# A change to a kernel

A Trainium2 kernel in raw Bass. Each change is traced through the code before it is run; then its result is given, and at the end why.

## The inputs

From the reference program:

~~~python
kernel_name = 'mk_conv_seq_d2_conv_nchw256_r2_6fe9de'
~~~

The reference program's inputs, by name, type and shape:

~~~text
x: float32 [8, 128, 32, 32]
L0_conv_norm_w: float32 [128]
L0_conv_norm_b: float32 [128]
L0_conv_wq: float32 [128, 128]
L0_conv_bq: float32 [128]
L0_conv_wk: float32 [128, 128]
L0_conv_bk: float32 [128]
L0_conv_wv: float32 [128, 128]
L0_conv_bv: float32 [128]
L0_conv_wp: float32 [128, 128]
L0_conv_bp: float32 [128]
L1_conv_w1: float32 [49, 32]
L1_conv_b1: float32 [32]
L1_conv_w2: float32 [32, 3]
L1_conv_b2: float32 [3]
L1_conv_wr: float32 [128, 128]
~~~

## The kernel

This version passes the check below. Parts that the changes do not touch are left out, as marked.

~~~python
from contextlib import ExitStack
import numpy as np
import concourse.bass as bass
from concourse import mybir
F32 = mybir.dt.float32
F32R = mybir.dt.float32r
ALU = mybir.AluOpType
ACT = mybir.ActivationFunctionType
AX = mybir.AxisListType
B, C, SIDE = 8, 128, 32
N = SIDE * SIDE
P = 128
HALF = 512
TILES = N // P
GROUPS = 16
GN_EPS = 1e-6
SCALE = float(C) ** -0.5
TAPS = 7
NK = TAPS * TAPS
KEPS = 1e-8
NZ = 7
CH = 16 * NZ
NF = (NK + 1) // 2
UA = 2 * CH + 2 * NF
UB = 4 * NZ
UR = UA + TILES * UB
UO = CH
def ana_cols(t):
    def pair(k):
        return 2 * UA + UB * (2 * k + 1)
    own = min(t, TILES - 1 - t)
    start = sum(pair(k) for k in range(own))
    width = UA + UB * (own + 1)
    if t < TILES // 2:
        return start, width, UO
    return start + UA + UB * own, width, UO - UB * (own + 1)
FIRST, LAST = TILES // 2 - 1, TILES - 1
UW = sum(2 * UA + UB * (2 * k + 1) for k in range(TILES // 2))
TILE_ORDER = (FIRST, 0, 1, 2, 4, 5, 6, 7)
HID = 32
T_U1, T_U2, T_PR, T_EX, T_COS = 0, HALF, 2 * HALF, 2 * HALF + 2 * P, 2 * HALF + 2 * P + 2 * CH
T_END = T_COS + N
K_MID, K_LO, K_ROWS = 32, 64, 96
LO = 64
M_EYE, M_AVG, M_MASK, M_SEL = 0, P, 2 * P, 2 * P + 16
M_XY = M_SEL + K_ROWS
M_ONES = M_XY + 2
M_MEAN = M_ONES + NK
M_SELT = M_MEAN + 1
M_END = M_SELT + K_ROWS
ML_P2, ML_P = 0, 1
ML_ABS, ML_BIG = 3, 5
ML_TINY, ML_RB = 6, 7
ML_S, ML_A = 8, 10
ML_SQ, ML_N2, ML_NR = 12, 14, 15
ML_M, ML_D = 16, 17
ML_GE = 18
ML_SC, ML_SGN = 20, 22
ML_NN, ML_RN = 23, 24
ML_UV = 25
ML_LAM, ML_L2 = 27, 28
ML_E, ML_K, ML_RS = 29, 30, 31
ML_END = 32
GAM = 2 * NZ * CH
def parts(a):
    def rounded(v):
        bits = v.view(np.uint32)
        return ((bits + 0x7ff + ((bits >> 12) & 1)) & 0xfffff000).astype(np.uint32).view(np.float32)
    full = a.astype(np.float32)
    hi = rounded(full)
    return hi, rounded((full - hi).astype(np.float32))
def shape_tables():
    h = np.arange(SIDE)
    z = np.stack([f(2 * np.pi * u * h / SIDE) for u in (13, 14, 15) for f in (np.cos, np.sin)]
                 + [np.cos(np.pi * h)], 1)
    z /= np.linalg.norm(z, axis=0)
    u = np.arange(-SIDE // 2, SIDE // 2)
    dft = np.exp(-2j * np.pi * np.outer(u, h) / SIDE) / np.sqrt(SIDE)
    r = TAPS // 2
    d = np.stack([np.exp(-2j * np.pi * a * h / SIDE) for a in range(-r, r + 1)])
    o = []
    for a in range(-r, r + 1):
        wrapped = np.zeros((SIDE, SIDE))
        for row in range(SIDE):
            if not 0 <= row + a < SIDE:
                wrapped[row, (row + a) % SIDE] = 1
        o.append(z.T @ (dft.conj().T @ wrapped @ dft) @ z)
    o = np.stack(o)
    taps = [(a, b) for a in range(TAPS) for b in range(TAPS)]
    ana = np.zeros((P, UW))
    centre = taps[:NF]
    for t in range(TILES):
        start, _, at = ana_cols(t)
        over = start + UO - at
        own = start + UA + UB * t if t < TILES // 2 else start
        for hl in range(4):
            hh = 4 * t + hl
            for w in range(SIDE):
                row = hl * SIDE + w
                ana[row, over + w * NZ:over + (w + 1) * NZ] = z[hh]
                ph = np.array([2 * np.pi * ((a - r) * hh + (b - r) * w) / SIDE for a, b in centre])
                ana[row, over + 2 * CH:over + 2 * CH + NF] = np.cos(ph) / SIDE
                ana[row, over + 2 * CH + NF:over + UA] = -np.sin(ph) / SIDE
                ana[row, own + hl * NZ:own + (hl + 1) * NZ] = z[w]
    syn = np.zeros((P, T_END))
    for w in range(16):
        for q in range(NZ):
            syn[w * NZ + q, T_U1 + w:T_U1 + HALF:16] = -z[:, q]
            syn[w * NZ + q, T_U2 + w * SIDE:T_U2 + (w + 1) * SIDE] = -z[:, q]
    for c in range(2):
        for hl in range(16):
            for a in range(NZ):
                for q in range(NZ):
                    v = z[16 * c + hl, a]
                    syn[hl * NZ + q, T_PR + c * P + a * NZ + q] = v
                    for half in (0, LO):
                        syn[half + a * NZ + q, T_EX + c * CH + hl * NZ + q] = -v
    for third in (0, K_MID, K_LO):
        syn[third:third + NF, T_COS:T_COS + N] = \
            np.stack([np.outer(d[a], d[b]).real.ravel() for a, b in centre])
    g1 = np.stack([np.einsum("rs,w->swr", o[a], d[b]).real.reshape(NZ, -1) for a, b in taps])
    g1 = g1.reshape(NK, NZ, 2, CH).transpose(0, 2, 1, 3).reshape(NK, -1)
    g3 = np.stack([np.kron(o[a], o[b]).real for a, b in taps]).reshape(NK, -1)
    g = np.concatenate([g1, g3], 1)
    g = ((g + g[::-1]) / 2)[:NF]
    gam = np.zeros((K_ROWS, GAM + NK * NK))
    for third in (0, K_MID, K_LO):
        gam[third:third + NF] = g
    misc = np.zeros((P, M_END))
    misc[:, M_EYE:M_EYE + P] = np.eye(P)
    misc[:, M_AVG:M_AVG + P] = np.kron(np.eye(GROUPS), np.full((C // GROUPS,) * 2, GROUPS / C))
    for row in range(CH):
        misc[row, M_MASK + row // NZ] = 1
    for i, (a, b) in enumerate(taps):
        for third in (0, K_MID, K_LO):
            misc[i, M_SEL + third + min(i, NK - 1 - i)] = 1
            t = b * TAPS + a
            misc[i, M_SELT + third + min(t, NK - 1 - t)] = 1
        misc[i, M_XY:M_XY + 2] = (b - r, a - r)
    misc[:, M_ONES:M_ONES + NK] = 1
    misc[:, M_MEAN] = 1.0 / C
    ana_hi, ana_lo = parts(ana)
    syn_hi, syn_lo = parts(syn)
    gam_hi, gam_lo = parts(gam)
    syn_hi[K_MID:K_LO, T_COS:] = syn_lo[K_MID:K_LO, T_COS:]
    gam_hi[K_MID:K_LO] = gam_lo[K_MID:K_LO]
    return {"anah": ana_hi, "anal": ana_lo, "synh": syn_hi,
            "synl": np.ascontiguousarray(syn_lo[:, 0:T_COS]), "gam": gam_hi,
            "misc": misc.astype(np.float32)}
def attention_filter_kernel(nc, x, norm_w, norm_b, wq, bq, wk, bk, wv, bv, wp, bp, w1, b1, w2, b2,
                            wr, xt, anah, anal, synh, synl, gam, misc, out):
    x_v = x.rearrange("b c h w -> b c (h w)")
    out_v = out.rearrange("b c h w -> c b (h w)")
    with ExitStack() as ctx:
        def sb(name, shape, dt=F32):
            return ctx.enter_context(nc.sbuf_tensor(name, shape, dt))
        def sem(name):
            return ctx.enter_context(nc.semaphore(name))
        X = sb("X", [P, B * N])
        T = sb("T", [P, N])
        XTF = sb("XTF", [P, N])
        HNH, HNL = sb("HNH", [P, N], F32R), sb("HNL", [P, N], F32R)
        QH, QL = sb("QH", [P, N], F32R), sb("QL", [P, N], F32R)
        KH, KL = sb("KH", [P, N], F32R), sb("KL", [P, N], F32R)
        VH, VL = sb("VH", [P, TILES, P], F32R), sb("VL", [P, TILES, P], F32R)
        E = sb("E", [P, 4 * N])
        ETH = sb("ETH", [P, 2 * TILES * HALF], F32R)
        ETL = sb("ETL", [P, 2 * TILES * HALF], F32R)
        XTH, XTL = sb("XTH", [P, TILES, P], F32R), sb("XTL", [P, TILES, P], F32R)
        R = sb("R", [P, B * UR])
        ANH, ANL = sb("ANH", [P, UW], F32R), sb("ANL", [P, UW], F32R)
        MISC = sb("MISC", [P, M_END])
        WRAW = E[:, 0:5 * P].rearrange("p (i c) -> p i c", i=5)
        WT = E[:, 5 * P:9 * P].rearrange("p (i c) -> p i c", i=4)
        WPT = E[:, 9 * P:10 * P]
        WH, WL = sb("WH", [P, 4, P], F32R), sb("WL", [P, 4, P], F32R)
        VEC = sb("VEC", [P, 6])
        WVF = sb("WVF", [P, P])
        BQS, BVP = sb("BQS", [P, 1]), sb("BVP", [P, 1])
        BV = sb("BV", [P, B])
        STAT = sb("STAT", [P, 12])
        MV = sb("MV", [P, 2])
        GM, GD, GS = sb("GM", [P, 1]), sb("GD", [P, 1]), sb("GS", [P, 1])
        GA, GB = sb("GA", [P, 1]), sb("GB", [P, 1])
        GAO = sb("GAO", [P, 1])
        MINUS_HALF, ONE = sb("MINUS_HALF", [P, 1]), sb("ONE", [P, 1])
        PLUS_HALF = sb("PLUS_HALF", [P, 1])
        UNUSED = sb("UNUSED", [P, 1])
        NMX, RS, RI = sb("NMX", [P, 2]), sb("RS", [P, 4]), sb("RI", [P, 4])
        W1, B1, W2 = sb("W1", [NK, HID]), sb("B1", [HID, 1]), sb("W2", [HID, 3])
        B2 = sb("B2", [NK, 3])
        C25, W1S, HIDV = sb("C25", [NF, B]), sb("W1S", [NF, HID]), sb("HIDV", [HID, B])
        ML = sb("ML", [NK, ML_END, B])
        FR = R[:, :].rearrange("p (b u) -> p b u", b=B)[:, :, UO + 2 * CH:UO + UA]
        K = sb("K", [NK, B])
        K3 = sb("K3", [K_ROWS, 2 * B], F32R)
        PS = ctx.enter_context(nc.psum_tensor("PS", [P, 8 * HALF], F32))
        eye = MISC[:, M_EYE:M_EYE + P]
        avg = MISC[:, M_AVG:M_AVG + P]
        QI, KI, VI, RI_ = 0, 1, 2, 3
        def s_bank(t):
            return PS[:, (t % 2) * N:(t % 2 + 1) * N]
        def bank(i, n=HALF, parts=P):
            return PS[0:parts, i * HALF:i * HALF + n]
        ET_BANK, PV_BANK, MISC_BANK = 4, 6, 7
        K3_AT = 96
        GN1_AT, GN2_AT, GN3_AT, W1S_AT = 256, 288, 304, 320
        LAST_PV_BANK, LAST_U_BANK = 0, 1
        MIX_BANK = (5, 7)
        at = [0]
        def carve(n):
            a = at[0]
            at[0] += n
            return ETH[:, a:a + n], ETL[:, a:a + n]
        SYH, SYL = carve(T_END)
        RTH, RTL = carve(4 * P)
        V3 = carve(P)[0]
        VTH, VTL = carve(4 * P)
        GH, GL = carve(4 * CH)
        ZH, ZL = carve(N)
        KB = carve(P)[0]
        GAM3R, GAMR = carve(NK * NK)
        GAM3R, GAMR = GAM3R[0:K_ROWS, :], GAMR[0:K_ROWS, 0:GAM]
        KHAT, KX, ZF, GF = E[:, 0:N], E[:, N:2 * N], E[:, 2 * N:3 * N], E[:, 3 * N:3 * N + 4 * CH]
        RST = T[:, 0:4 * P]
        R3S = T[0:NK, 4 * P:5 * P]
        G3S = T[0:NK, 7 * P:8 * P]
        GC = T[0:CH, 5 * P:5 * P + B * 4 * NZ]
        G3C = E[0:NK, 3 * N + 4 * CH:3 * N + 4 * CH + B * NK]
        names = """
            d_x0 d_xs d_xt d_w d_w2 d_vec d_misc d_ana d_syn d_mlp d_gam d_out
            g_one g_zero p_wt v_wpt v_wt p_bvp v_bvp v_bqs a_wh v_wl p_w1s v_w1s a_root
            v_st p_gn1 p_gn2 v_gn g_gn v_t a_hh v_hl g_hl
            p_q a_qh v_ql p_k a_kh v_kl p_vf a_vh g_vl
            a_oh v_ol p_op p_bv v_bv v_gao
            p_s v_mx a_exp v_ri g_scl p_tr a_hi v_lo
            p_pv v_x1 g_x1 p_xt a_xh v_xl p_u a_ur
            v_m2 a_mag p_c25 v_c25 p_hid v_hid p_par v_ml v_n2 g_nr a_lam v_ex a_ex p_sum v_k
            p_k3 a_k3 v_k3 g_g3z p_g v_g
            g_rst p_rt a_rth v_rtl p_r3 a_r3 v_g3s p_v3 a_v3h v_v3l v_gf a_gh v_gl p_vt a_vth v_vtl
            a_kbh p_kh a_kh2 g_kx p_z v_z a_zh g_zl v_zl p_o v_o""".split()
        s = {n: sem(n) for n in names}
        block = ctx.enter_context(nc.Block())
        def passes(hi1, lo1, hi2, lo2):
            return ((hi1, hi2), (hi1, lo2), (lo1, hi2))
        def attention(run, eng):
            run(0, True, False, True)
            with eng.Fori(1, B - 1) as b:
                run(b, True, True, True)
            run(B - 1, True, True, False)
            run(B, False, True, False)
        def synthesis(first, step, eng):
            first()
            step(0, 3)
            with eng.Fori(1, B - 3) as i:
                step(i, 3)
            for i in range(B - 3, B):
                step(i, B - 1 - i)
        def xt_half(k):
            return XTF[:, k * HALF:(k + 1) * HALF].rearrange("p (j c) -> p j c", c=P)
        def is_later(n):
            return not isinstance(n, int) or n > 0
        @block.sync
        def _(sp):
            sp.dma_start(MISC[:], misc).then_inc(s["d_misc"], 16)
            for i, w in ((0, wq), (1, wk), (4, wr)):
                sp.dma_start(WRAW[:, i, :], w).then_inc(s["d_w"], 16)
            sp.wait_ge(s["d_vec"], 16 * 6)
            sp.dma_start(W1[:], w1).then_inc(s["d_mlp"], 16)
            sp.dma_start(B1[:], b1.rearrange("(c a) -> c a", a=1)).then_inc(s["d_mlp"], 16)
            sp.dma_start(W2[:], w2).then_inc(s["d_mlp"], 16)
            sp.dma_start(B2[:], b2.rearrange("(a c) -> a c", a=1).broadcast_to([NK, 3]))\
                .then_inc(s["d_mlp"], 16)
            sp.dma_start(XTF[:], xt[0]).then_inc(s["d_xt"], 16)
            for b in range(1, B):
                sp.dma_start(X[:, b * N:(b + 1) * N], x_v[b]).then_inc(s["d_xs"], 16)
            with sp.Fori(1, B) as b:
                sp.wait_ge(s["g_hl"], 2 * b)
                sp.dma_start(XTF[:], xt[bass.ds(b, 1), :, :].rearrange("a p n -> (a p) n"))\
                    .then_inc(s["d_xt"], 16)
            with sp.Fori(0, B - 1) as b:
                sp.wait_ge(s["v_o"], 2 * b + 2)
                sp.dma_start(out_v[:, bass.ds(b, 1), :], X[:, bass.ds(b * N, N)])\
                    .then_inc(s["d_out"], 16)
            for h in range(2):
                half = slice(h * HALF, (h + 1) * HALF)
                sp.wait_ge(s["v_o"], 2 * (B - 1) + h + 1)
                sp.dma_start(out_v[:, B - 1, half], X[:, (B - 1) * N + h * HALF:][:, 0:HALF])\
                    .then_inc(s["d_out"], 16)
            sp.wait_ge(s["d_out"], 16 * (B + 1))
        @block.tensor
        def _(pe):
            def mm(o, a, b_, start, stop):
                return pe.matmul(o, a, b_, start=start, stop=stop)
            pe.wait_ge(s["d_misc"], 16)
            def group_norm_mean(n, bk_):
                pe.wait_ge(s["v_st"], 3 * n + 3)
                mm(bank(bk_)[:, GN1_AT:GN1_AT + 1], avg, MV[:, 0:1], True, True)\
                    .then_inc(s["p_gn1"], 1)
            def group_norm_variance(n, bk_):
                pe.wait_ge(s["v_gn"], 6 * n + 2)
                mm(bank(bk_)[:, GN2_AT:GN2_AT + 1], avg, GD[:], True, True).then_inc(s["p_gn2"], 1)
            def unused(n):
                for _ in range(n):
                    mm(bank(ET_BANK + 1), avg, MISC[:, 0:HALF], True, True)
            unused(1)
            group_norm_mean(0, PV_BANK)
            pe.wait_ge(s["d_w"], 16 * 3)
            pe.wait_ge(s["d_w2"], 16 * 2)
            for slot, i in enumerate((0, 1, 3, 4)):
                ins = pe.transpose(bank(MISC_BANK)[:, slot * P:(slot + 1) * P], WRAW[:, i, :], eye)
            ins.then_inc(s["p_wt"], 1)
            group_norm_variance(0, PV_BANK)
            pe.wait_ge(s["v_wpt"], 1)
            pe.wait_ge(s["v_gn"], 3)
            pe.wait_ge(s["d_vec"], 16 * 6)
            mm(bank(PV_BANK)[:, 0:P], WRAW[:, 2, :], WPT, True, True)
            mm(bank(PV_BANK)[:, P:P + 1], WPT, VEC[:, 4:5], True, True).then_inc(s["p_bvp"], 1)
            unused(2)
            def group_norm_bias(n):
                pe.wait_ge(s["v_gn"], 6 * n + 6)
                mm(bank(MISC_BANK)[:, GN3_AT:GN3_AT + 1], WVF[:], GB[:], True, True)\
                    .then_inc(s["p_bv"], 1)
            def project(of, w, done, base):
                for h in range(2):
                    if base == 0 and not is_later(of):
                        pe.wait_ge(s["v_hl"], h + 1)
                    elif base == 0:
                        pe.wait_ge(s["g_hl"], 2 * of + h - 1)
                    o = PS[:, base + h * HALF:base + (h + 1) * HALF]
                    for n, (a, r) in enumerate(passes(WH[:, w, :], WL[:, w, :],
                                                      HNH[:, h * HALF:(h + 1) * HALF],
                                                      HNL[:, h * HALF:(h + 1) * HALF])):
                        ins = mm(o, a, r, n == 0, n == 2)
                    ins.then_inc(s[done], 1)
            def scores(b, t):
                q0 = slice(t * P, (t + 1) * P)
                for n, (a, r) in enumerate(passes(QH[:, q0], QL[:, q0], KH, KL)):
                    if t == 0 and n == 0:
                        pe.wait_ge(s["v_ql"], 2 * b + 2)
                        pe.wait_ge(s["a_kh"], 2 * b + 2)
                    if t == 0 and n == 1:
                        pe.wait_ge(s["v_kl"], 2 * b + 2)
                    for h in range(2):
                        ins = mm(s_bank(t)[:, h * HALF:(h + 1) * HALF], a,
                                 r[:, h * HALF:(h + 1) * HALF], n == 0, n == 2)
                ins.then_inc(s["p_s"], 1)
            def transposes(b, t):
                pe.wait_ge(s["g_scl"], TILES * b + t + 1)
                for k in range(2):
                    if is_later(b) or t > 0:
                        pe.wait_ge(s["v_lo"], 2 * (TILES * b + t) + k - 1)
                    for j in range(4):
                        c0 = (t % 4) * N + (4 * k + j) * P
                        ins = pe.transpose(bank(ET_BANK + k)[:, j * P:(j + 1) * P],
                                           E[:, c0:c0 + P], eye)
                    ins.then_inc(s["p_tr"], 1)
            def values(b, h, c, pv=PV_BANK):
                if c == 0:
                    pe.wait_ge(s["v_lo"], 16 * b + 8 * h + 8)
# ... lines 361 to 366 left out
                for j in (2 * c, 2 * c + 1):
                    e0 = (h * TILES + j) * HALF
                    for n, (a, r) in enumerate(passes(VH[:, j, :], VL[:, j, :],
                                                      ETH[:, e0:e0 + HALF], ETL[:, e0:e0 + HALF])):
                        ins = mm(bank(pv), a, r, j == 0 and n == 0, j == TILES - 1 and n == 2)
                if c == 3:
                    ins.then_inc(s["p_pv"], 1)
                if h == 1 and c == 1:
                    ins.then_inc(s["p_vf"], 1)
            def out_project(p, h, nxt):
# ... lines 377 to 384 left out
                d_ = slice(h * HALF, (h + 1) * HALF)
                for n, (a, r) in enumerate(passes(WH[:, VI, :], WL[:, VI, :],
                                                  HNH[:, d_], HNL[:, d_])):
                    ins = mm(bank(MISC_BANK), a, r, n == 0, n == 2)
                ins.then_inc(s["p_op"], 1)
            def x1_transposes(p, h):
                pe.wait_ge(s["v_x1"], 2 * p + h + 1)
                for j in range(4):
                    c0 = h * HALF + j * P
                    ins = pe.transpose(bank(MISC_BANK)[:, j * P:(j + 1) * P], T[:, c0:c0 + P], eye)
                ins.then_inc(s["p_xt"], 1)
            def features(t, o):
                start, width, at = ana_cols(t)
                cols = slice(start, start + width)
                for n, (a, r) in enumerate(passes(XTH[:, t, :], XTL[:, t, :],
                                                  ANH[:, cols], ANL[:, cols])):
                    ins = pe.matmul(o[:, at:at + width], a, r, start=t == FIRST and n == 0,
                                    stop=t == LAST and n == 2, skip_group_check=True)
                return ins
            def analysis(p):
                pe.wait_ge(s["v_xl"], 2 * p + 2)
                pe.wait_ge(s["d_ana"], 32)
                for t in TILE_ORDER:
                    ins = features(t, bank(MISC_BANK))
                ins.then_inc(s["p_u"], 1)
            def rt(n):
                pe.wait_ge(s["g_rst"], 2 * n + 2)
                if is_later(n):
                    pe.wait_ge(s["v_rtl"], n)
                else:
                    pe.wait_ge(s["v_lo"], 2 * TILES * B)
                for i, c in enumerate((1, 2, 3, 0)):
                    ins = pe.transpose(bank(4)[0:CH, i * P:(i + 1) * P],
                                       RST[:, c * CH:(c + 1) * CH], eye)
                ins.then_inc(s["p_rt"], 1)
            def r3(n, after_mix=True):
                pe.wait_ge(s["v_rtl"], n + 1)
                pe.wait_ge(s["d_syn"], 32)
                if after_mix:
                    pe.wait_ge(s["v_o"], 2 * n - 3)
                m = 0
                for c in range(2):
                    w = slice(T_PR + c * P, T_PR + (c + 1) * P)
                    d_ = slice((2 + c) * P, (3 + c) * P)
                    for a, r in passes(SYH[0:CH, w], SYL[0:CH, w], RTH[0:CH, d_], RTL[0:CH, d_]):
                        ins = mm(bank(5)[:, 0:P], a, r, m == 0, m == 5)
                        m += 1
                ins.then_inc(s["p_r3"], 1)
            def v3(n):
                pe.wait_ge(s["a_r3"], n + 1)
                pe.wait_ge(s["v_g3s"], n + 1)
                mm(bank(5)[:, P:2 * P], G3S, R3S, True, True).then_inc(s["p_v3"], 1)
            def vt(n):
                pe.wait_ge(s["v_gl"], n + 1)
                for i in range(4):
                    d_ = slice(i * P, (i + 1) * P)
                    g = slice(i * CH, (i + 1) * CH)
                    jobs = list(passes(GH[0:CH, g], GL[0:CH, g], RTH[0:CH, d_], RTL[0:CH, d_]))
                    if i >= 2:
                        if i == 2:
                            pe.wait_ge(s["v_v3l"], n + 1)
                        w = slice(T_EX + (i - 2) * CH, T_EX + (i - 1) * CH)
                        jobs += [(SYH[:, w], V3), (SYL[0:NK, w], V3[0:NK, :])]
                    for m, (a, r) in enumerate(jobs):
                        ins = mm(bank(6)[0:CH, d_], a, r, m == 0, m == len(jobs) - 1)
                ins.then_inc(s["p_vt"], 1)
            def khat(n, h):
                if h == 0:
                    pe.wait_ge(s["a_kbh"], n + 1)
                if is_later(n):
                    pe.wait_ge(s["a_kh2"], 2 * n + h - 1)
                w = slice(T_COS + h * HALF, T_COS + (h + 1) * HALF)
                mm(bank(2 + h), KB[0:K_ROWS, :], SYH[0:K_ROWS, w], True, True)\
                    .then_inc(s["p_kh"], 1)
            def z(b, h):
                pe.wait_ge(s["v_vtl"], b + 1)
                jobs = []
                d_ = slice((2 + h) * P, (3 + h) * P)
                for a, r in passes(VTH[0:CH, d_], VTL[0:CH, d_], SYH[0:CH, T_U2:T_U2 + HALF],
                                   SYL[0:CH, T_U2:T_U2 + HALF]):
                    jobs.append((bank(h), a, r))
                w = slice(T_U1 + h * 256, T_U1 + (h + 1) * 256)
                grid = bank(h).rearrange("c (h w) -> c h w", w=SIDE)
                for i in range(2):
                    d_ = slice(i * P, (i + 1) * P)
                    for a, r in passes(VTH[0:CH, d_], VTL[0:CH, d_], SYH[0:CH, w], SYL[0:CH, w]):
                        jobs.append((grid[:, :, 16 * i:16 * (i + 1)], a,
                                     r.rearrange("c (h w) -> c h w", w=16)))
                for m, (o, a, r) in enumerate(jobs):
                    ins = mm(o, a, r, m == 0, m == len(jobs) - 1)
                ins.then_inc(s["p_z"], 1)
            def mix(b, h, last=False):
                if last:
                    pe.wait_ge(s["v_zl"], h + 1)
                else:
                    pe.wait_ge(s["g_zl"], 2 * b + h + 1)
                if is_later(b):
                    pe.wait_ge(s["v_o"], 2 * b + h - 1)
                d_ = slice(h * HALF, (h + 1) * HALF)
                for m, (a, r) in enumerate(passes(WH[:, RI_, :], WL[:, RI_, :],
                                                  ZH[:, d_], ZL[:, d_])):
                    ins = mm(bank(MIX_BANK[h]), a, r, m == 0, m == 2)
                ins.then_inc(s["p_o"], 1)
            def image(b, cur, prev, nxt):
                p = b - 1
                if not prev:
                    pe.wait_ge(s["v_wl"], 1)
                    project(0, QI, "p_q", 0)
                    project(0, KI, "p_k", N)
                pv = PV_BANK if cur else LAST_PV_BANK
                for t in range(TILES):
                    if prev and t == 0:
                        values(p, 0, 2)
                    if cur:
                        if t >= 2:
                            pe.wait_ge(s["a_exp"], TILES * b + t - 1)
                        scores(b, t)
                        if t >= 2:
                            transposes(b, t - 2)
                    if prev:
                        if t == 1:
                            transposes(p, 7)
                            values(p, 0, 3)
                        if t == 2:
                            values(p, 1, 0, pv=pv)
                            out_project(p, 0, nxt)
                        if t == 3:
                            values(p, 1, 1, pv=pv)
                            x1_transposes(p, 0)
                        if t == 4:
                            values(p, 1, 2, pv=pv)
                    else:
                        if t == 3:
                            pe.wait_ge(s["d_mlp"], 16 * 4)
                            mm(bank(PV_BANK)[0:NF, W1S_AT:W1S_AT + HID],
                               MISC[0:NK, M_SEL:M_SEL + NF], W1[:], True, True)\
                                .then_inc(s["p_w1s"], 1)
                    if t == 4:
                        if prev:
                            pe.wait_ge(s["v_xl"], 2 * p + 1)
                        if cur:
                            group_norm_bias(b)
                        if nxt:
                            group_norm_mean(b + 1, MISC_BANK)
                    if nxt and t == 5:
                        group_norm_variance(b + 1, MISC_BANK)
                    if prev and t == 5:
                        if not cur:
                            rt(0)
                        values(p, 1, 3, pv=pv)
                    if t == 6:
                        if prev:
                            out_project(p, 1, nxt)
                        if cur:
                            if not prev:
                                pe.wait_ge(s["v_w1s"], 1)
                            values(b, 0, 0)
                    if t == 7:
                        if not cur:
                            o = bank(LAST_U_BANK)
                            for k in TILE_ORDER[:TILES // 2]:
                                features(k, o)
                        if prev:
                            x1_transposes(p, 1)
                        if cur:
                            values(b, 0, 1)
                if cur:
                    transposes(b, 6)
                    if nxt:
                        pe.wait_ge(s["a_exp"], TILES * b + TILES - 1)
                        project(b + 1, QI, "p_q", 0)
                        pe.wait_ge(s["a_exp"], TILES * b + TILES)
                        project(b + 1, KI, "p_k", N)
                    if prev:
                        analysis(p)
                else:
                    pe.wait_ge(s["v_xl"], 2 * p + 2)
                    for k in TILE_ORDER[TILES // 2:]:
                        ins = features(k, o)
                    ins.then_inc(s["p_u"], 1)
                    r3(0, after_mix=False)
            attention(image, pe)
            A, D = bank(6), bank(7)
            pe.wait_ge(s["a_mag"], 1)
            for b in range(B):
                ins = mm(A[0:NF, b:b + 1], R[:, b * UR + UO + 2 * CH + NF:b * UR + UO + UA],
                         MISC[:, M_MEAN:M_MEAN + 1], True, True)
            ins.then_inc(s["p_c25"], 1)
            pe.wait_ge(s["v_c25"], 1)
            mm(D[0:HID, 0:B], W1S[:], C25[:], True, True).then_inc(s["p_hid"], 1)
            pe.wait_ge(s["v_hid"], 1)
            for j in range(3):
                ins = mm(A[0:NK, 32 + j * B:32 + (j + 1) * B],
                         W2[:, j:j + 1].broadcast_to([HID, NK]), HIDV[:], True, True)
            ins.then_inc(s["p_par"], 1)
            def kernel_and_borders():
                pe.wait_ge(s["a_ex"], 1)
                mm(A[0:NK, 64:64 + B], MISC[0:NK, M_ONES:M_ONES + NK], ML[:, ML_K, :], True, True)\
                    .then_inc(s["p_sum"], 1)
                pe.wait_ge(s["v_k"], 1)
                for g, w in enumerate((M_SEL, M_SELT)):
                    ins = mm(A[0:K_ROWS, K3_AT + g * B:K3_AT + (g + 1) * B],
                             MISC[0:NK, w:w + K_ROWS], K[:], True, True)
                ins.then_inc(s["p_k3"], 1)
                pe.wait_ge(s["v_k3"], 1)
                pe.wait_ge(s["a_r3"], 1)
                pe.wait_ge(s["d_gam"], 32)
                for i in range(2 * NZ):
                    ins = mm(bank(5)[0:CH, i * 2 * B:(i + 1) * 2 * B],
                             GAMR[:, i * CH:(i + 1) * CH], K3[:], True, True)
                ins.then_inc(s["p_g"], 1)
                for i in range(NK):
                    ins = mm(bank(4)[0:NK, i * B:(i + 1) * B], GAM3R[:, i * NK:(i + 1) * NK],
                             K3[:, 0:B], True, True)
                ins.then_inc(s["p_g"], 1)
            def first():
                kernel_and_borders()
                khat(0, 0)
                pe.wait_ge(s["v_g"], 3)
                v3(0)
                vt(0)
                khat(0, 1)
                rt(1)
            def step(i, more):
                z(i, 0)
                if more:
                    r3(i + 1, after_mix=is_later(i))
                z(i, 1)
                if more:
                    v3(i + 1)
                    khat(i + 1, 0)
                    khat(i + 1, 1)
                    vt(i + 1)
                mix(i, 0, last=more == 0)
                if more > 1:
                    rt(i + 2)
                mix(i, 1, last=more == 0)
            synthesis(first, step, pe)
        @block.scalar
        def _(act):
            act.dma_start(X[:, 0:N], x_v[0]).then_inc(s["d_x0"], 16)
            for i, w in ((3, wp), (2, wv)):
                act.dma_start(WRAW[:, i, :], w).then_inc(s["d_w2"], 16)
            for i, v in enumerate((norm_w, norm_b, bq, bk, bv, bp)):
                act.dma_start(VEC[:, i:i + 1], v.rearrange("(c a) -> c a", a=1))\
                    .then_inc(s["d_vec"], 16)
            act.wait_ge(s["g_one"], 2)
            act.wait_ge(s["g_zero"], 1)
            act.activation(UNUSED[:], ONE[:], ACT.Exp).then_inc(s["a_ur"], 1)
            act.wait_ge(s["v_wt"], 4)
            act.activation(WH[:], WT, ACT.Copy).then_inc(s["a_wh"], 1)
            def hn_hi(b, prev):
                act.wait_ge(s["v_t"], b + 2)
                if prev:
                    act.wait_ge(s["p_op"], 2 * b - 2)
                act.activation(HNH[:], XTF[:], ACT.Copy).then_inc(s["a_hh"], 1)
            def value_hi(b, k, prev):
                act.wait_ge(s["d_xt"], 16 * b + 16)
                if prev and k == 0:
                    act.wait_ge(s["p_vf"], b)
                if prev and k == 1:
                    act.wait_ge(s["p_pv"], 2 * b)
                act.activation(VH[:, 4 * k:4 * k + 4, :], xt_half(k), ACT.Copy)\
                    .then_inc(s["a_vh"], 1)
            def out_hi(p, h, pv=PV_BANK):
                act.wait_ge(s["p_pv"], 2 * p + h + 1)
                act.activation(HNH[:, h * HALF:(h + 1) * HALF], bank(pv), ACT.Identity,
                               scale=GAO[:, 0:1]).then_inc(s["a_oh"], 1)
            for h in range(2):
                act.wait_ge(s["v_t"], h + 1)
                act.activation(HNH[:, h * HALF:(h + 1) * HALF], T[:, h * HALF:(h + 1) * HALF],
                               ACT.Copy).then_inc(s["a_hh"], 1)
            def project_hi(dst, base, bias, done, out_sem, b):
                for h in range(2):
                    act.wait_ge(s[done], 2 * b + h + 1)
                    act.activation(dst[:, h * HALF:(h + 1) * HALF],
                                   PS[:, base + h * HALF:base + (h + 1) * HALF], ACT.Identity,
                                   bias=bias).then_inc(s[out_sem], 1)
            def exp(b, t):
                act.wait_ge(s["v_mx"], TILES * b + t + 1)
                act.activation(E[:, (t % 4) * N:(t % 4 + 1) * N], s_bank(t), ACT.Exp,
                               bias=NMX[:, t % 2:t % 2 + 1],
                               accum_out=RS[:, t % 4:t % 4 + 1]).then_inc(s["a_exp"], 1)
            def et_hi(b, t):
                h, i = t // 4, t % 4
                et = ETH[:, :].rearrange("p (h j n) -> p h j n", h=2, j=TILES)
                for k in range(2):
                    act.wait_ge(s["p_tr"], 2 * (TILES * b + t) + k + 1)
                    act.activation(et[:, h, 4 * k:4 * k + 4, i * P:(i + 1) * P],
                                   bank(ET_BANK + k).rearrange("p (j n) -> p j n", j=4),
                                   ACT.Copy).then_inc(s["a_hi"], 1)
            def misc_hi(dst, done, n, out_sem):
                act.wait_ge(s[done], n)
                act.activation(dst, bank(MISC_BANK).rearrange("p (j n) -> p j n", j=4), ACT.Copy)\
                    .then_inc(s[out_sem], 1)
            def k_hi(n):
                if is_later(n):
                    act.wait_ge(s["p_kh"], 2 * n)
                else:
                    act.wait_ge(s["v_k3"], 1)
                act.activation(KB[0:K_ROWS, :], K3[:, bass.ds(n, 1)].bitcast(F32)
                               .broadcast_to([K_ROWS, P]), ACT.Copy).then_inc(s["a_kbh"], 1)
            def g_hi(n):
                act.wait_ge(s["v_gf"], n + 1)
                if is_later(n):
                    act.wait_ge(s["p_vt"], n)
                act.activation(GH[0:CH, :], GF[0:CH, :], ACT.Copy).then_inc(s["a_gh"], 1)
            def khat_copy(n, h):
                act.wait_ge(s["p_kh"], 2 * n + h + 1)
                if is_later(n):
                    act.wait_ge(s["g_kx"], 2 * n + h - 1)
                act.activation(KHAT[:, h * HALF:(h + 1) * HALF], bank(2 + h), ACT.Copy)\
                    .then_inc(s["a_kh2"], 1)
            def copy(dst, src, done, n, out_sem):
                act.wait_ge(s[done], n)
                act.activation(dst, src, ACT.Copy).then_inc(s[out_sem], 1)
            def z_hi(b, h):
                d_ = slice(h * HALF, (h + 1) * HALF)
                copy(ZH[:, d_], ZF[:, d_], "v_z", 2 * b + h + 1, "a_zh")
            def rt_hi(n):
                copy(RTH[0:CH, :], bank(4, HALF, CH), "p_rt", n + 1, "a_rth")
            def r3_copy(n):
                copy(R3S, bank(5, P, NK), "p_r3", n + 1, "a_r3")
            def v3_hi(n):
                copy(V3, bank(5)[:, P:2 * P], "p_v3", n + 1, "a_v3h")
            def vt_hi(n):
                copy(VTH[0:CH, :], bank(6, HALF, CH), "p_vt", n + 1, "a_vth")
            def image(b, cur, prev, nxt):
                p = b - 1
                if not cur:
                    act.wait_ge(s["a_ur"], 1)
                    act.activation(UNUSED[:], ONE[:], ACT.Sqrt).then_inc(s["a_root"], 1)
                if not prev:
                    act.wait_ge(s["v_bqs"], 1)
                    project_hi(QH, 0, BQS[:, 0:1], "p_q", "a_qh", b)
                    project_hi(KH, N, VEC[:, 3:4], "p_k", "a_kh", b)
                pv = PV_BANK if cur else LAST_PV_BANK
                for t in range(TILES):
                    if prev and t == 4:
                        misc_hi(XTH[:, 0:4, :], "p_xt", 2 * p + 1, "a_xh")
                    if cur and t >= 2:
                        et_hi(b, t - 2)
                    if prev and t == 1:
                        et_hi(p, 7)
                        out_hi(p, 0)
                    if cur:
                        exp(b, t)
                    if t == 5 and not cur:
                        rt_hi(0)
                    if prev and t == 5:
                        out_hi(p, 1, pv)
                    if cur and t == (3 if prev else 0):
                        value_hi(b, 0, prev)
                    if cur and t == (5 if prev else 1):
                        value_hi(b, 1, prev)
                    if nxt and t == 6:
                        hn_hi(b + 1, prev)
                if prev:
                    misc_hi(XTH[:, 4:8, :], "p_xt", 2 * p + 2, "a_xh")
                if cur:
                    et_hi(b, 6)
                if nxt:
                    project_hi(QH, 0, BQS[:, 0:1], "p_q", "a_qh", b + 1)
                    project_hi(KH, N, VEC[:, 3:4], "p_k", "a_kh", b + 1)
# ... lines 749 to 761 left out
            def first():
                act.wait_ge(s["v_ml"], 3)
                act.activation(ML[:, ML_LAM, :], ML[:, ML_P2, :], ACT.Exp).then_inc(s["a_lam"], 1)
                act.wait_ge(s["v_ex"], 1)
                act.activation(ML[:, ML_K, :], ML[:, ML_E, :], ACT.Exp, scale=-1.0)\
                    .then_inc(s["a_ex"], 1)
                act.wait_ge(s["p_k3"], 1)
                act.activation(K3[:], bank(6)[0:K_ROWS, K3_AT:K3_AT + 2 * B], ACT.Copy)\
                    .then_inc(s["a_k3"], 1)
                k_hi(0)
                g_hi(0)
                khat_copy(0, 0)
                v3_hi(0)
                vt_hi(0)
                khat_copy(0, 1)
                k_hi(1)
                rt_hi(1)
# ... lines 779 to 797 left out
        def _(dve):
            TT, TS, STT = dve.tensor_tensor, dve.tensor_scalar, dve.scalar_tensor_tensor
            def stats(n):
                for h in range(2):
                    dve.bn_stats(STAT[:, 6 * h:6 * h + 6], X[:, bass.ds(n * N + h * HALF, HALF)])\
                        .then_inc(s["v_st"], 1)
                dve.wait_ge(s["v_st"], 3 * n + 2)
            def stats_end():
                dve.bn_aggr(MV[:], STAT[:]).then_inc(s["v_st"], 1)
            def group_norm_a(n, bk_):
                dve.wait_ge(s["p_gn1"], n + 1)
                TT(GM[:], bank(bk_)[:, GN1_AT:GN1_AT + 1], MV[:, 0:1], ALU.subtract)\
                    .then_inc(s["v_gn"], 1)
                dve.wait_ge(s["v_gn"], 6 * n + 1)
                TS(GD[:], GM[:], GM[:, 0:1], MV[:, 1:2], ALU.mult, ALU.add)\
                    .then_inc(s["v_gn"], 1)
            def group_norm_b(n, bk_):
                dve.wait_ge(s["p_gn2"], n + 1)
                TS(GS[:], bank(bk_)[:, GN2_AT:GN2_AT + 1], GN_EPS, None, ALU.add)\
                    .then_inc(s["v_gn"], 1)
            def group_norm_c(n):
                if is_later(n):
                    dve.wait_ge(s["v_gao"], n)
                    dve.wait_ge(s["p_bv"], n)
                dve.wait_ge(s["g_gn"], n + 1)
                TS(GA[:], GD[:], VEC[:, 0:1], None, ALU.mult).then_inc(s["v_gn"], 1)
                dve.wait_ge(s["v_gn"], 6 * n + 4)
                TS(GS[:], GM[:], MV[:, 0:1], GA[:, 0:1], ALU.add, ALU.mult)\
                    .then_inc(s["v_gn"], 1)
                dve.wait_ge(s["v_gn"], 6 * n + 5)
                TS(GB[:], GS[:], -1.0, VEC[:, 1:2], ALU.mult, ALU.add).then_inc(s["v_gn"], 1)
                dve.wait_ge(s["v_gn"], 6 * n + 6)
            def bias_of(n):
                dve.wait_ge(s["p_bv"], n + 1)
                TT(BV[:, n:n + 1] if isinstance(n, int) else BV[:, bass.ds(n, 1)],
                   bank(MISC_BANK)[:, GN3_AT:GN3_AT + 1], BVP[:], ALU.add).then_inc(s["v_bv"], 1)
# ... lines 834 to 839 left out
            dve.tensor_copy(WPT, mb[:, 2 * P:3 * P]).then_inc(s["v_wpt"], 1)
            TS(WT[:, QI, :], mb[:, 0:P], SCALE, None, ALU.mult).then_inc(s["v_wt"], 1)
            dve.tensor_copy(WT[:, KI, :], mb[:, P:2 * P]).then_inc(s["v_wt"], 1)
            dve.tensor_copy(WT[:, RI_, :], mb[:, 3 * P:4 * P]).then_inc(s["v_wt"], 1)
# ... lines 844 to 851 left out
            def hn(b):
                dve.wait_ge(s["g_vl"], 2 * b)
                TS(XTF[:], X[:, bass.ds(b * N, N)], GA[:], GB[:],
                   ALU.mult, ALU.add).then_inc(s["v_t"], 1)
# ... lines 856 to 858 left out
            dve.wait_ge(s["a_wh"], 1)
            TT(WL[:], WT, WH[:].bitcast(F32), ALU.subtract).then_inc(s["v_wl"], 1)
            for h in range(2):
                d_ = slice(h * HALF, (h + 1) * HALF)
                dve.wait_ge(s["a_hh"], h + 1)
                TT(HNL[:, d_], T[:, d_], HNH[:, d_].bitcast(F32), ALU.subtract)\
                    .then_inc(s["v_hl"], 1)
            dve.wait_ge(s["v_bvp"], 1)
            def project_lo(dst, hi, base, bias, done, out_sem, b):
                for h in range(2):
                    d_ = slice(h * HALF, (h + 1) * HALF)
                    dve.wait_ge(s[done], 2 * b + h + 1)
                    STT(out=dst[:, d_], in0=PS[:, base + h * HALF:base + (h + 1) * HALF],
                        scalar=bias, in1=hi[:, d_].bitcast(F32), op0=ALU.add, op1=ALU.subtract)\
                        .then_inc(s[out_sem], 1)
            def row_max(b, t):
                dve.wait_ge(s["p_s"], TILES * b + t + 1)
                dve.tensor_reduce(NMX[:, t % 2:t % 2 + 1], s_bank(t), AX.X, ALU.max, negate=True)\
                    .then_inc(s["v_mx"], 1)
            def row_sum(b, t):
                dve.wait_ge(s["a_exp"], TILES * b + t + 1)
                dve.reciprocal(RI[:, t % 4:t % 4 + 1], RS[:, t % 4:t % 4 + 1])\
                    .then_inc(s["v_ri"], 1)
            def et_lo(b, t):
                h, i = t // 4, t % 4
                etl, eth = (e[:, :].rearrange("p (h j n) -> p h j n", h=2, j=TILES)
                            for e in (ETL, ETH))
                for k in range(2):
                    dve.wait_ge(s["a_hi"], 2 * (TILES * b + t) + k + 1)
                    part = (slice(None), h, slice(4 * k, 4 * k + 4), slice(i * P, (i + 1) * P))
                    TT(etl[part], bank(ET_BANK + k).rearrange("p (j n) -> p j n", j=4),
                       eth[part].bitcast(F32), ALU.subtract).then_inc(s["v_lo"], 1)
            def misc_lo(lo, hi, done, n, out_sem):
                dve.wait_ge(s[done], n)
                TT(lo, bank(MISC_BANK).rearrange("p (j n) -> p j n", j=4), hi.bitcast(F32),
                   ALU.subtract).then_inc(s[out_sem], 1)
            def out_lo(p, h, pv=PV_BANK):
                d_ = slice(h * HALF, (h + 1) * HALF)
                dve.wait_ge(s["a_oh"], 2 * p + h + 1)
                STT(out=HNL[:, d_], in0=bank(pv), scalar=GAO[:, 0:1],
                    in1=HNH[:, d_].bitcast(F32), op0=ALU.mult, op1=ALU.subtract)\
                    .then_inc(s["v_ol"], 1)
            def residual(p, h):
                dve.wait_ge(s["p_op"], 2 * p + h + 1)
                dve.wait_ge(s["v_bv"], p + 1)
                dve.wait_ge(s["g_x1"], 2 * p + 1)
                STT(out=T[:, h * HALF:(h + 1) * HALF], in0=bank(MISC_BANK),
                    scalar=BV[:, bass.ds(p, 1)], in1=X[:, bass.ds(p * N + h * HALF, HALF)],
                    op0=ALU.add, op1=ALU.add).then_inc(s["v_x1"], 1)
            def lo(dst, full, hi, done, n, out_sem):
                dve.wait_ge(s[done], n)
                TT(dst, full, hi.bitcast(F32), ALU.subtract).then_inc(s[out_sem], 1)
            def g_full(n):
                if is_later(n):
                    dve.wait_ge(s["v_gl"], n)
                gc = GC[:, bass.ds(n * 4 * NZ, 4 * NZ)]
                TT(GF[0:CH, :].rearrange("p (c w q) -> p c w q", c=4, w=16),
                   gc.rearrange("p (c a q) -> p c a q", c=4, a=1).broadcast_to([CH, 4, 16, NZ]),
                   MISC[0:CH, M_MASK:M_MASK + 16].rearrange("p (c w q) -> p c w q", c=1, q=1)
                   .broadcast_to([CH, 4, 16, NZ]), ALU.mult).then_inc(s["v_gf"], 1)
            def g3_copy(n):
                if is_later(n):
                    dve.wait_ge(s["p_v3"], n)
                dve.tensor_copy(G3S.rearrange("p (s c) -> p s c", s=2)[:, :, 0:NK],
                                G3C[:, bass.ds(n * NK, NK)].rearrange("p (s c) -> p s c", s=1)
                                .broadcast_to([NK, 2, NK])).then_inc(s["v_g3s"], 1)
            def g_lo(n):
                dve.wait_ge(s["v_gf"], n + 1)
                lo(GL[0:CH, :], GF[0:CH, :], GH[0:CH, :], "a_gh", n + 1, "v_gl")
            def rt_lo(n):
                lo(RTL[0:CH, :], bank(4, HALF, CH), RTH[0:CH, :], "a_rth", n + 1, "v_rtl")
            def v3_lo(n):
                lo(V3[LO:P, :], bank(5)[LO:P, P:2 * P], V3[LO:P, :], "a_v3h", n + 1, "v_v3l")
            def vt_lo(n):
                lo(VTL[0:CH, :], bank(6, HALF, CH), VTH[0:CH, :], "a_vth", n + 1, "v_vtl")
            def z_sum(b, h):
                d_ = slice(h * HALF, (h + 1) * HALF)
                dve.wait_ge(s["p_z"], 2 * b + h + 1)
                dve.wait_ge(s["g_kx"], 2 * b + h + 1)
                if is_later(b):
                    dve.wait_ge(s["g_zl"], 2 * b + h - 1)
                TT(ZF[:, d_], bank(h), KX[:, d_], ALU.add).then_inc(s["v_z"], 1)
            def z_lo_last(h):
                d_ = slice(h * HALF, (h + 1) * HALF)
                lo(ZL[:, d_], ZF[:, d_], ZH[:, d_], "a_zh", 2 * (B - 1) + h + 1, "v_zl")
            def result(b, h):
                dve.wait_ge(s["p_o"], 2 * b + h + 1)
                xs = X[:, bass.ds(b * N + h * HALF, HALF)]
                TT(xs, bank(MIX_BANK[h]), xs, ALU.add).then_inc(s["v_o"], 1)
# ... lines 948 to 1007 left out
            A, D = bank(6), bank(7)
# ... lines 1009 to 1018 left out
            def small(ins):
                ml[0] += 1
                ins.then_inc(s["v_ml"], 1)
            def settle():
                dve.wait_ge(s["v_ml"], ml[0])
            def m(i, n=1):
                return ML[:, i:i + n, :]
            def wide(i, n):
                return m(i).broadcast_to([NK, n, B])
            def params():
                dve.wait_ge(s["p_par"], 1)
                for j, row in enumerate((ML_P, ML_P + 1, ML_P2)):
                    small(TS(ML[:, row, :], A[0:NK, 32 + j * B:32 + (j + 1) * B], B2[:, j:j + 1],
                             None, ALU.add))
                settle()
# ... lines 1034 to 1100 left out
            def g_columns():
                dve.wait_ge(s["p_g"], 1)
                for g in range(2):
                    dve.tensor_copy(GC.rearrange("p (b c) -> p c b", b=B)
                                    [:, g * 2 * NZ:(g + 1) * 2 * NZ, :],
                                    bank(5)[0:CH, 0:4 * NZ * B]
                                    .rearrange("p (c b) -> p c b", b=2 * B)
                                    [:, :, g * B:(g + 1) * B]).then_inc(s["v_g"], 1)
                dve.wait_ge(s["v_g"], 2)
            def g3_columns():
                dve.wait_ge(s["p_g"], 2)
                dve.tensor_copy(G3C.rearrange("p (b c) -> p c b", b=B),
                                bank(4)[0:NK, 0:NK * B].rearrange("p (c b) -> p c b", b=B))\
                    .then_inc(s["v_g"], 1)
                dve.wait_ge(s["v_g"], 3)
                dve.wait_ge(s["g_g3z"], 1)
            def first():
                params()
                mlp_kernel()
                g_columns()
                g_full(0)
                g_lo(0)
                g3_columns()
                g3_copy(0)
                v3_lo(0)
                g_full(1)
                g3_copy(1)
                vt_lo(0)
                rt_lo(1)
# ... lines 1130 to 1150 left out
        def _(pool):
            TT = pool.tensor_tensor
# ... lines 1153 to 1158 left out
            def rstd(n):
                pool.wait_ge(s["v_gn"], 6 * n + 3)
                TT(GD[:], GS[:], MINUS_HALF[:], ALU.pow).then_inc(s["g_gn"], 1)
            def hn_lo(b):
                pool.wait_ge(s["a_hh"], b + 2)
                for h in range(2):
                    d_ = slice(h * HALF, (h + 1) * HALF)
                    TT(HNL[:, d_], XTF[:, d_], HNH[:, d_].bitcast(F32), ALU.subtract)\
                        .then_inc(s["g_hl"], 1)
            def value_lo(b, k):
                pool.wait_ge(s["a_vh"], 2 * b + k + 1)
                TT(VL[:, 4 * k:4 * k + 4, :], xt_half(k),
                   VH[:, 4 * k:4 * k + 4, :].bitcast(F32), ALU.subtract).then_inc(s["g_vl"], 1)
            rstd(0)
            def scale(b, t):
                pool.wait_ge(s["v_ri"], TILES * b + t + 1)
                e = E[:, (t % 4) * N:(t % 4 + 1) * N]
                TT(e, e, RI[:, t % 4:t % 4 + 1].broadcast_to([P, N]), ALU.mult)\
                    .then_inc(s["g_scl"], 1)
            def keep_x1(p, h):
                pool.wait_ge(s["v_x1"], 2 * p + h + 1)
                pool.tensor_copy(X[:, bass.ds(p * N + h * HALF, HALF)],
                                 T[:, h * HALF:(h + 1) * HALF]).then_inc(s["g_x1"], 1)
            def rst(n):
                if is_later(n):
                    pool.wait_ge(s["p_rt"], n)
                else:
                    pool.wait_ge(s["p_xt"], 2 * B - 1)
                    pool.wait_ge(s["g_x1"], 2 * B)
                pool.tensor_copy(RST[:, 0:3 * CH], R[:, bass.ds(n * UR, 3 * CH)])\
                    .then_inc(s["g_rst"], 1)
                pool.tensor_copy(RST[:, 3 * CH:4 * CH], R[:, bass.ds(n * UR + UO + UA, CH)])\
                    .then_inc(s["g_rst"], 1)
            def k_x1(n, h):
                d_ = slice(h * HALF, (h + 1) * HALF)
                pool.wait_ge(s["a_kh2"], 2 * n + h + 1)
                if is_later(n):
                    pool.wait_ge(s["v_z"], 2 * n + h - 1)
                TT(KX[:, d_], KHAT[:, d_], X[:, bass.ds(n * N + h * HALF, HALF)], ALU.mult)\
                    .then_inc(s["g_kx"], 1)
            def z_lo(b, h):
                d_ = slice(h * HALF, (h + 1) * HALF)
                pool.wait_ge(s["a_zh"], 2 * b + h + 1)
                TT(ZL[:, d_], ZF[:, d_], ZH[:, d_].bitcast(F32), ALU.subtract)\
                    .then_inc(s["g_zl"], 1)
            def image(b, cur, prev, nxt):
                p = b - 1
                for t in range(TILES):
# ... lines 1207 to 1225 left out
                    if not cur and t == 2:
                        pool.wait_ge(s["p_pv"], 2 * B - 1)
                        pool.dma_start(SYH, synh).then_inc(s["d_syn"], 16)
                        pool.dma_start(SYL[:, 0:T_COS], synl).then_inc(s["d_syn"], 16)
            attention(image, pool)
            pool.wait_ge(s["p_xt"], 2 * B)
# ... lines 1232 to 1240 left out
            def first():
                rst(1)
                k_x1(0, 0)
                k_x1(0, 1)
                rst(2)
            def step(i, more):
                if more:
                    z_lo(i, 0)
                    z_lo(i, 1)
                    k_x1(i + 1, 0)
                    k_x1(i + 1, 1)
                if more > 2:
                    rst(i + 3)
            synthesis(first, step, pool)
_ORDER = ["x", "L0_conv_norm_w", "L0_conv_norm_b", "L0_conv_wq", "L0_conv_bq", "L0_conv_wk",
          "L0_conv_bk", "L0_conv_wv", "L0_conv_bv", "L0_conv_wp", "L0_conv_bp", "L1_conv_w1",
          "L1_conv_b1", "L1_conv_w2", "L1_conv_b2", "L1_conv_wr"]
def kernel(**inputs):
    import concourse.bacc as bacc
    from concourse.bass_utils import run_bass_kernel_spmd
    nc = bacc.Bacc("TRN2", target_bir_lowering=False, num_devices=1)
# ... lines 1262 to 1266 left out
    for name, a in named:
        arrays[f"in_{name}"] = a
        args.append(nc.dram_tensor(f"in_{name}", a.shape, mybir.dt.from_np(a.dtype),
                                   kind="ExternalInput").ap())
    out = nc.dram_tensor("out_0", (B, C, SIDE, SIDE), F32, kind="ExternalOutput").ap()
# ... lines 1272 to 1275 left out
~~~

## The check

Each version is built for the chip and then run in the instruction-level simulator with its race detector on. The run must end, and the outputs must be finite and agree with the reference within bounds. A version can fail by a data race, a semaphore race, a deadlock, NaN or inf, wrong values, a read of memory that it has not written, or a refusal by the build. The simulator fills memory that was never written with NaN and refuses most reads of bytes that still belong to an earlier tile. The race detector takes semaphore waits and drains, with what follows from them, as order. Queue order serves between TensorE's matmuls and transposes, except in the row-tile case below; on another engine it does not order a compute instruction's write after an earlier compute instruction's read, whatever the distance. It also counts as data races, when nothing orders them, two engines on one PSUM bank and 32-partition quadrant, reads included; two matmuls from different row tiles of one tiling mode into one bank and quadrant; and two Pool instructions in which different Q7 cores both read or both write the same 16 partitions, the cores being counted from each operand's start partition. A wait on an engine's compute instruction covers its earlier compute instructions. Most reads of SBUF or PSUM bytes last written under another tensor's name are refused, padding included.

## Change 1, to the kernel above

~~~diff
--- before.py
+++ after.py
@@ -163,7 +163,9 @@
         QH, QL = sb("QH", [P, N], F32R), sb("QL", [P, N], F32R)
         KH, KL = sb("KH", [P, N], F32R), sb("KL", [P, N], F32R)
         VH, VL = sb("VH", [P, TILES, P], F32R), sb("VL", [P, TILES, P], F32R)
-        E = sb("E", [P, 4 * N])
+        with nc.sbuf_tensor("E", [P, 4 * N], F32) as E:
+            pass
+        SYE = sb("SYE", [P, 4 * N], F32R)
         ETH = sb("ETH", [P, 2 * TILES * HALF], F32R)
         ETL = sb("ETL", [P, 2 * TILES * HALF], F32R)
         XTH, XTL = sb("XTH", [P, TILES, P], F32R), sb("XTL", [P, TILES, P], F32R)
@@ -212,7 +214,8 @@
             a = at[0]
             at[0] += n
             return ETH[:, a:a + n], ETL[:, a:a + n]
-        SYH, SYL = carve(T_END)
+        carve(T_END)
+        SYH, SYL = SYE[:, 0:T_END], SYE[:, 4096 - T_END:4096]
         RTH, RTL = carve(4 * P)
         V3 = carve(P)[0]
         VTH, VTL = carve(4 * P)
~~~

### Trace

1. The diff, hunk by hunk.
 - Hunk 1: `E` ([P, 4096] F32, 16384 bytes per partition) is opened in a `with` whose body is `pass`, so its space is released at once. `SYE` ([P, 4096] F32R, same size) is then allocated. Every view built on `E` (WRAW, WT, WPT, KHAT, KX, ZF, GF, G3C) stays.
 - Hunk 2: `carve(T_END)` still advances `at`, so RTH and later carves keep their places. `SYH` becomes `SYE[:, 0:T_END]` and `SYL` becomes `SYE[:, 4096 - T_END:4096]`. No semaphore, wait or PSUM bank is touched.

2. Space. `E` is released and an equal `SYE` follows, so the total is the old one. The released bytes are the next ones handed out, so `SYE` column c is `E` column c. Operand kinds are unchanged: `SYH` and `SYL` were F32R in SBUF before and still are.

3. Numbers for the columns. T_PR = 1024, T_EX = 1280, T_COS = 1280 + 224 = 1504, T_END = 1504 + 1024 = 2528. `SYH` is SYE columns 0..2527. `SYL` starts at 4096 - 2528 = 1568 and runs to 4095. Do the two views share bytes? Two tables of 2528 need 5056 columns and only 4096 exist, so columns 1568..2527 belong to both views.

4. Is the shared part really written twice? `pool.dma_start(SYH, synh)` writes the whole view, columns 0..2527. `pool.dma_start(SYL[:, 0:T_COS], synl)` writes 1504 columns from 1568, that is 1568..3071. The limit to T_COS trims only the tail 3072..4095. Columns 1568..2527 (960 of them, on all 128 partitions) are written by both.

5. Does anything order these two writes? The lines are adjacent on the Pool queue, with one wait before both: `pool.wait_ge(s["p_pv"], 2 * B - 1)`. Each increments `d_syn` by 16 and nothing waits between them. The Trainium skill's page on DMA says that two DMAs through the same engine or queue are not ordered in their writes, and that the completion semaphore is the only order. This is a write-write overlap that nothing orders, on every run.

6. Can the DMAs hit attention's use of `E`? They are issued in the last image at t == 2 after p_pv reaches 15. That count comes from `values(7, 0, 3)`, which the PE issues after `transposes(7, 7)` at t == 1. Those transposes are the last readers of attention's `E`, and they waited on `g_scl` = 64, which follows all `exp` and `scale` writes. Earlier uses of `E` as weights are long past. This side is ordered.

7. Does the first read of the table find the right name? `r3(0)` waits `d_syn` 32 and reads `SYH` at 1024..1279 and `SYL` at 1568+1024 = 2592..2847. Both were written under SYE and lie outside the doubled part, so these reads close.

8. `khat(0, 0)` reads `SYH` at 1504..2015 on rows 0..95. Columns 1568..2015 hold whichever DMA landed last, so the cosine table may be replaced by synl columns 0..447.

9. Next, the later views on the same bytes. KHAT is E 0..1023, KX 1024..2047, ZF 2048..3071, GF 3072..3519, G3C 3520..3911. `khat_copy(0, 0)` writes 0..511 under `E`, over T_U1 of `SYH`. `k_x1(0, 0)` writes 1024..1535 after `a_kh2` 1, while `vt(0)` reads `SYH` at T_EX 1280..1503. `vt` waits `v_gl`, `v_v3l`, and the Pool waits only `a_kh2`, so a second unordered pair stands there.

10. In `step(0, 3)`, `z(0, 0)` reads `SYH[0:CH, 512:1024]` and 0..255 after `khat_copy` has put KHAT there. Those bytes were last written under `E` and are read under `SYE`, which the check refuses as well. `z_sum` also writes ZF over the `SYL` part. This comes later than step 5.

11. RTH, V3, VTH, GH, ZH, KB and the gamma tables keep their carved columns, since `at` advances as before. GF and G3C begin at 3072, just past the last column `SYL` receives, so those two do not meet the tables. The hidden parts of `step`, `kernel` and `values` do not affect steps 4 and 5.

12. Weighing. The earliest fault is the pair of table DMAs over columns 1568..2527, issued back to back in the last attention image, certain on every schedule. The T_EX against KX pair is a further race in the synthesis start, and the cross-name read in `z(0, 0)` comes after. The forecast is a data race, with a refused read as the alternative if the two same-queue DMAs were taken as ordered.

Verdict before the run: it fails with a data race (chance of passing: 2 in 100).

### Result

The version failed with a data race.

~~~text
RaceCondition: Single-core race (core 0)
WRITE(SYE) without proper synchronization with prior op WRITE(SYE) that updates d_syn to 16, but this WRITE only waited on d_syn >= 0. Both are SDMA packets (numbered per (queue, engine) ring, over the whole run, in the order their producers registered them): prior is packets on SWDGE queue 0 (qPoolDynamic) engines 0,1,2,3,4,5,6,7,8,9,10,11,12,13,14,15 (#2 on engine 0); current is packets on SWDGE queue 0 (qPoolDynamic) engines 0,1,2,3,4,5,6,7,8,9,10,11,12,13,14,15 (#3 on engine 0): same ring (engine 0), but no packet from #2 up to (not including) #3 carries DMB or WB, and a bit on the later p [cut]
Prior Instruction I-2921 :  PL DMACopy wait:S[p_pv]>=15 out=[dt.float32r@SYE_set:[[4096, 128], [1, 2528]]] in=[dt.float32@in_synh_set:[[2528, 128], [1, 2528]]] queue=qPoolDynamic mode=Copy oob_is_err=True cce_op=AluOpType.bypass single_packet=False ant_dge_precooked=False  update:S[d_syn]+=16
Current Instruction I-2922 :  PL DMACopy out=[dt.float32r@SYE_set+1568:[[4096, 128], [1, 1504]]] in=[dt.float32@in_synl_set:[[1504, 128], [1, 1504]]] queue=qPoolDynamic mode=Copy oob_is_err=True cce_op=AluOpType.bypass single_packet=False ant_dge_precooked=False  update:S[d_syn]+=16
~~~

## Trying a fix

Steps 4 and 5 found it: I-2921 writes SYE columns 0 to 2527, I-2922 writes 1504 columns from 1568, nothing waited between. `SYL` needs only T_COS columns, so starting at 2592 separates them. Steps 9 and 10 require the synthesis views to leave `E` too.

~~~diff
--- before.py
+++ after.py
@@ -167,6 +167,10 @@
             pass
         SYE = sb("SYE", [P, 4 * N], F32R)
-        ETH = sb("ETH", [P, 2 * TILES * HALF], F32R)
-        ETL = sb("ETL", [P, 2 * TILES * HALF], F32R)
+        with nc.sbuf_tensor("ETH", [P, 2 * TILES * HALF], F32R) as ETH:
+            pass
+        SPH = sb("SPH", [P, 2 * TILES * HALF], F32)
+        with nc.sbuf_tensor("ETL", [P, 2 * TILES * HALF], F32R) as ETL:
+            pass
+        SPL = sb("SPL", [P, 2 * TILES * HALF], F32)
         XTH, XTL = sb("XTH", [P, TILES, P], F32R), sb("XTL", [P, TILES, P], F32R)
         R = sb("R", [P, B * UR])
@@ -216,5 +220,5 @@
             return ETH[:, a:a + n], ETL[:, a:a + n]
         carve(T_END)
-        SYH, SYL = SYE[:, 0:T_END], SYE[:, 4096 - T_END:4096]
+        SYH, SYL = SYE[:, 0:T_END], SYE[:, 4096 - T_COS:4096]
         RTH, RTL = carve(4 * P)
         V3 = carve(P)[0]
@@ -225,10 +229,10 @@
         GAM3R, GAMR = carve(NK * NK)
         GAM3R, GAMR = GAM3R[0:K_ROWS, :], GAMR[0:K_ROWS, 0:GAM]
-        KHAT, KX, ZF, GF = E[:, 0:N], E[:, N:2 * N], E[:, 2 * N:3 * N], E[:, 3 * N:3 * N + 4 * CH]
+        KHAT, KX, ZF, GF = SPH[:, 0:N], SPH[:, N:2 * N], SPL[:, 0:N], SPL[:, N:N + 4 * CH]
         RST = T[:, 0:4 * P]
         R3S = T[0:NK, 4 * P:5 * P]
         G3S = T[0:NK, 7 * P:8 * P]
         GC = T[0:CH, 5 * P:5 * P + B * 4 * NZ]
-        G3C = E[0:NK, 3 * N + 4 * CH:3 * N + 4 * CH + B * NK]
+        G3C = SPL[0:NK, N + 4 * CH:N + 4 * CH + B * NK]
         names = """
             d_x0 d_xs d_xt d_w d_w2 d_vec d_misc d_ana d_syn d_mlp d_gam d_out
~~~

The tables fill SYE columns 0 to 2527 and 2592 to 4095, disjoint. The working views take columns 0 to 2047 of `SPH` and 0 to 1863 of `SPL`, inside the 2528 that `carve(T_END)` leaves idle; their first writes follow the last attention matmuls through `p_kh`, `p_g` and `p_z`. Space is unchanged if released bytes are reused at once, as for `E`. Hidden lines that name `E` directly remain a risk, but a pass is likely. Chance of passing: 86 in 100.

The patched version passed the check.

The pass confirms that disjoint table ranges, with the working views outside `E`, satisfy the check; it was not run on a chip. This cures the fault, adds no wait, and keeps the tables in `SYE`. It gives up the idle `carve(T_END)` columns of `ETH` and `ETL` and the use of `E` in synthesis. The two hunks that move the views were not tested apart from the `SYL` shift. No printed place is left to mend.

## Why change 1 failed

The deciding rule is in the Trainium skill's DMA page and in the settled order of one ring: a later packet's write is not ordered after an earlier packet's write, so adjacent issue on one queue does not order two DMAs that write the same bytes; a wait on the first one's completion semaphore before the second is issued does. Before the change `carve(T_END)` protected these lines, with one table in `ETH` and the other in `ETL`. A chip would be harmed: each doubled column can keep only one table's value, and both are read later, by `khat` and by `z`. Ordering the DMAs would not save both.

The trace in hindsight. The forecast was right; steps 3 to 5 decided it, and their counts hold.

Step 10 is false in part: it says `z(0, 0)` reads `SYH[0:CH, 512:1024]` "after `khat_copy` has put KHAT there". Columns 512..1023 are written by `khat_copy(0, 1)`, which Scalar issues after `vt_hi(0)`, while `z(0, 0)` waits only on `v_vtl` at 1. That pair is unordered; only the read of 0..255 follows a copy.

Step 2's claim that `SYE` lies on the bytes of `E` rests on how the allocator reuses released space, and steps 9 and 10 rest on it. The patched version's pass supports the reuse: the declared tensors would otherwise need more than the 224 KiB of a partition. No message prints the exact columns, though. The further faults of steps 9 and 10 were never shown by a run, because the patched version moved the working views out of `E` in the same try as it moved `SYL`.

To carry over. When two tables are moved into one tensor, add start and length of each against its width, then check whether the DMAs that fill them overlap; adjacent issue on one queue does not order their writes. Then check every later view of the same bytes.
